# A change to a kernel

A Trainium2 kernel in raw Bass. Each change is traced through the code before it is run; then its result is given, and at the end why.

## The inputs

From the reference program:

~~~python
kernel_name = 'mk_perceiver_d4_seqx_r4_7a2e2a'
~~~

The reference program's inputs, by name, type and shape:

~~~text
x: float32 [8, 64, 256]
ctx_1024: float32 [8, 1601, 256]
mask_BxS2_if1: int32 [8, 1601]
L0_xattn_gamma_media: float32 [256]
L0_xattn_beta_media: float32 [256]
L0_xattn_gamma_lat: float32 [256]
L0_xattn_beta_lat: float32 [256]
L0_xattn_Wq: float32 [256, 1024]
L0_xattn_bq: float32 [1024]
L0_xattn_Wkv: float32 [256, 2048]
L0_xattn_bkv: float32 [2048]
L0_xattn_Wo: float32 [1024, 256]
L0_xattn_bo: float32 [256]
L0_attn_ln1_w: float32 [4, 256]
L0_attn_ln1_b: float32 [4, 256]
L0_attn_attn_w: float32 [4, 256, 768]
L0_attn_attn_b: float32 [4, 768]
L0_attn_aproj_w: float32 [4, 256, 256]
L0_attn_aproj_b: float32 [4, 256]
L0_attn_ln2_w: float32 [4, 256]
L0_attn_ln2_b: float32 [4, 256]
L0_attn_fc_w: float32 [4, 256, 1024]
L0_attn_fc_b: float32 [4, 1024]
L0_attn_mproj_w: float32 [4, 1024, 256]
L0_attn_mproj_b: float32 [4, 256]
L0_ffn_gate_w: float32 [256, 8]
L0_ffn_gate_b: float32 [8]
L0_ffn_sw1: float32 [1, 256, 512]
L0_ffn_sb1: float32 [1, 512]
L0_ffn_sw2: float32 [1, 256, 256]
L0_ffn_sb2: float32 [1, 256]
L0_ffn_rw1: float32 [8, 256, 512]
L0_ffn_rb1: float32 [8, 512]
L0_ffn_rw2: float32 [8, 256, 256]
L0_ffn_rb2: float32 [8, 256]
L1_xattn_Wq: float32 [256, 256]
L1_xattn_Wk: float32 [256, 256]
L1_xattn_Wv: float32 [256, 256]
L1_xattn_Wo: float32 [256, 256]
L1_attn_Wq: float32 [256, 256]
L1_attn_Wk: float32 [256, 64]
L1_attn_Wv: float32 [256, 64]
L1_attn_Wo: float32 [256, 256]
L1_ffn_router_kernel_DE: float32 [256, 8]
L1_ffn_kernel_gating_EDF: float32 [8, 256, 512]
L1_ffn_kernel_up_EDF: float32 [8, 256, 512]
L1_ffn_kernel_down_EFD: float32 [8, 512, 256]
L2_xattn_Wq: float32 [256, 256]
L2_xattn_Wo: float32 [256, 256]
L2_attn_Wq: float32 [256, 256]
L2_attn_Wk: float32 [256, 256]
L2_attn_Wv: float32 [256, 256]
L2_attn_Wff: float32 [256, 256]
L2_attn_bff: float32 [256]
L2_ffn_switch_w: float32 [256, 8]
L2_ffn_switch_b: float32 [8]
L2_ffn_w1: float32 [8, 256, 1024]
L2_ffn_b1: float32 [8, 1024]
L2_ffn_w2: float32 [8, 1024, 256]
L2_ffn_b2: float32 [8, 256]
L3_xattn_Wq: float32 [256, 256]
L3_xattn_bq: float32 [256]
L3_xattn_Wk: float32 [256, 256]
L3_xattn_bk: float32 [256]
L3_xattn_Wv: float32 [256, 256]
L3_xattn_bv: float32 [256]
L3_xattn_Wo: float32 [256, 256]
L3_xattn_bo: float32 [256]
L3_attn_Wd: float32 [2, 256, 64]
L3_attn_bd: float32 [2, 64]
L3_attn_Wi: float32 [2, 256, 64]
L3_attn_bi: float32 [2, 64]
L3_attn_A_log: float32 [2, 64]
L3_attn_Wo: float32 [2, 64, 256]
L3_attn_bo: float32 [2, 256]
L3_attn_Ws: float32 [2, 64, 256]
L3_attn_bs: float32 [2, 256]
L3_attn_gamma: float32 [256]
L3_attn_beta: float32 [256]
L3_ffn_rw: float32 [8, 256]
L3_ffn_rb: float32 [8]
L3_ffn_w1: float32 [8, 256, 1024]
L3_ffn_b1: float32 [8, 1024]
L3_ffn_w2: float32 [8, 1024, 256]
L3_ffn_b2: float32 [8, 256]
L3_ffn_sw1: float32 [256, 1024]
L3_ffn_sb1: float32 [1024]
L3_ffn_sw2: float32 [1024, 256]
L3_ffn_sb2: float32 [256]
~~~

## The kernel

This version passes the check below. Parts that the changes do not touch are left out, as marked.

~~~python
from contextlib import ExitStack
import numpy as np
import concourse.bass as bass
from concourse import mybir
F32 = mybir.dt.float32
F32R = mybir.dt.float32r
I32 = mybir.dt.int32
ALU = mybir.AluOpType
ACT = mybir.ActivationFunctionType
AX = mybir.AxisListType
ds = bass.ds
P = 128
B, S, D = 8, 64, 256
N = B * S
T = N // P
K2 = D // P
KEYS = 1601
FULL = KEYS // P
TAIL = KEYS - FULL * P
KT = FULL + 1
H0, DH0 = 8, 128
H = 16
HD = D // H
HG = P // HD
E = 8
LAYERS = 4
CAP = N // E
BLOCKED = -1e30
EPS = 1e-5
TWO_PI = float(2 * np.pi)
ROUND = 1.5 * 2 ** 23
CHUNK = 512
COLS = dict(g_media=2, b_media=2, g_lat=2, b_lat=2, bq0=8, bv0=8,
            ln1_w=8, ln1_b=8, ln2_w=8, ln2_b=8, fc_b=32,
            sw_b1=36, l2_b1=64, l3_b1=72, bq3=2, bk3=2, bv3=2, bo_scan=4, bs_scan=4, bq3_quads=4)
CONSTS = dict(ident=P, same_batch=P, causal=P, diff=P, head_of=HG, first_of=E, spectrum=2 * S, basis=2 * D,
              split9=E + 1, rest9=1, own_half=2 * HD, fold=S, stack=2 * HD, head_of4=4,
              head_of4_top=4, head_of4_end=4, sel_rows=32, sel_sums=32)
ROWS = dict(bo0=D, aproj_b=LAYERS * D, mproj_b=LAYERS * D, gate_b=E, switch_b=E, router_b=E, bff2=D, bo3=D)
def offsets(widths):
    at, out = 0, {}
    for name, w in widths.items():
        out[name] = (at, w)
        at += w
    return out, at
def program(nc, A, out):
    with ExitStack() as ctx:
        def sb(name, shape, dt=F32):
            return ctx.enter_context(nc.sbuf_tensor(name, shape, dt))
        def sem(name):
            return ctx.enter_context(nc.semaphore(name))
# ... lines 52 to 75 left out
        SCRATCH = 30700
        scratch_at = nc.sbuf_base
        scratch = sb("scratch", [P, SCRATCH])
        ROUNDED_AT, ROUNDED = 3368, 26624
# ... lines 80 to 82 left out
        ps = ctx.enter_context(nc.psum_tensor("ps", [P, 8, CHUNK], F32))
        def col(name, i=0, w=1):
            a = col_at[name][0]
            return cols[:, a + i:a + i + w]
        def dcol(name, i):
            return cols[:, ds(i + col_at[name][0], 1)]
        def const(name, rows_=P):
            a, w = const_at[name]
            return consts[0:rows_, a:a + w]
        def row(name, i=0, w=None):
            a, full = row_at[name]
            return rows[0:1, a + i:a + i + (w or full)]
# ... lines 95 to 109 left out
        THREE = (("hi", "hi"), ("hi", "lo"), ("lo", "hi"))
        ident = const("ident")
        one_row = ones[0:1, :]
        def bank(i, w=CHUNK, p=P):
            return ps[0:p, i, 0:w]
# ... lines 115 to 166 left out
        def ln_pe(pe, s, n, src):
            pe.wait_ge(stage_done, s)
            for t in range(T):
                pe.wait_ge(ln_norm, 4 * n + t + 1)
                for k in range(K2):
                    ins = pe.transpose(ps[:, 2 * (t // 2) + k, (t % 2) * P:(t % 2 + 1) * P],
                                       src[:, t, k * P:(k + 1) * P], ident)
                if t % 2:
                    ins.then_inc(ln_turned, 1)
        def own(v):
            return v.bitcast(F32)
        def ffn_load(sp, par, first, second, third):
            for dst, src in (first, second, third):
                sp.dma_start(dst, src).then_inc(ffn_w[par], 16)
# ... lines 181 to 199 left out
        def ffn_act(act, h0, func, bias, hidden):
            for j in range(8):
                act.wait_ge(hid_psum, h0 + j + 1)
                act.activation(hidden[:, j, :], bank(j % 4), func, bias=bias(j)).then_inc(hid_ready, 1)
        def ffn_dve(dve, c, acc):
            for t in range(T):
                dve.wait_ge(y_psum, 4 * c + t + 1)
                dve.tensor_tensor(acc[:, t, :], bank(4 + t, D), acc[:, t, :], ALU.add).then_inc(y_used, 1)
            dve.drain()
        MSEM = [sem("moe_" + n) for n in ("logits_psum", "shifted", "exp", "cw_ready", "cwT_psum", "cwT_ready",
# ... lines 210 to 243 left out
            def counts(self, e):
                return e + self.c0, self.nh * e + self.h0, self.nh * e + self.g0, e // 2 + self.loads0[e % 2] + 1
            def b1_col(self, e, j):
                return col(self.b1, e * self.nh * (2 if self.glu else 1) + j)
            def first_layer(self, e, part):
                return self.w1[e % 2][part][:, :, 0:self.width]
            def second_layer(self, e, part):
                return self.w2[e % 2][part][:, 0:self.nh, :]
            def sp(self, sp, sources):
                sp.wait_ge(y_psum, 4 * self.c0)
                for e in range(self.experts):
                    if e >= 2:
                        sp.wait_ge(self.w1_split, self.m0 + e - 1)
                        sp.wait_ge(self.w2_split, self.m0 + e - 1)
                    ffn_load(sp, e % 2, *sources(e, e % 2))
# ... lines 259 to 326 left out
            def act_weights(self, act, e):
                c, h, g, loads = self.counts(e)
                act.wait_ge(ffn_w[e % 2], 48 * loads)
                act.activation(self.first_layer(e, "hi"), w1[e % 2][:, :, 0:self.width], ACT.Copy)\
                    .then_inc(self.w1_high, 1)
                act.activation(self.second_layer(e, "hi"), w2[e % 2][:, 0:self.nh, :], ACT.Copy)\
                    .then_inc(self.w2_high, 1)
            def dve_weights(self, dve, e):
                dve.wait_ge(self.w1_high, self.m0 + e + 1)
                dve.tensor_tensor(self.first_layer(e, "lo"), w1[e % 2][:, :, 0:self.width],
                                  own(self.first_layer(e, "hi")), ALU.subtract).then_inc(self.w1_split, 1)
                dve.wait_ge(self.w2_high, self.m0 + e + 1)
                dve.tensor_tensor(self.second_layer(e, "lo"), w2[e % 2][:, 0:self.nh, :],
                                  own(self.second_layer(e, "hi")), ALU.subtract).then_inc(self.w2_split, 1)
# ... lines 341 to 359 left out
            def one_hot(self, dve, pr, mx, oh):
                dve.tensor_reduce(mx, pr, AX.X, ALU.max)
                dve.drain()
                dve.tensor_tensor(self.eq, pr, mx.unsqueeze(2).to_broadcast([P, T, E]), ALU.is_equal)
                dve.drain()
                dve.tensor_tensor(self.eq, self.eq, const("first_of").unsqueeze(1).to_broadcast([P, T, E]), ALU.mult)
                dve.drain()
                dve.tensor_reduce(self.t1[:, 0:T], self.eq, AX.X, ALU.max)
                dve.drain()
                dve.tensor_tensor(oh, self.eq, self.t1[:, 0:T].unsqueeze(2).to_broadcast([P, T, E]), ALU.is_equal)
                dve.drain()
# ... lines 371 to 489 left out
        LSEM = {n: sem("local_" + n) for n in (
# ... lines 491 to 493 left out
        class Local:
            def __init__(self, order, slot, loads, scale, mask, kvsrc, extra_mask=False, grouped=False, bo=None):
# ... lines 496 to 505 left out
                (self.src64, self.kvt, self.q, self.k, self.v, self.sm, self.pT, self.o, self.oT, self.mx, self.rs,
                 self.keysT, self.maskt, self.keyrow, self.raw, self.keyraw, self.kraw) = carve(
                    (K2, N), (K2, P), (K2, P), (K2, HG, P), (D,), (H, P), (H, P), (D,), (K2, P), (H,), (H,),
                    (T, D), (T, P), (N,), (K2, P), (N,), (K2, P))
                self.kvsrc = self.src64 if kvsrc is None else kvsrc
            def group(self, t, g):
                return 2 * t + (2 * self.t0 + g + 1)
            def pe(self, pe, s):
                W = wp[self.slot]
# ... lines 515 to 526 left out
                with pe.Fori(0, T) as t:
# ... lines 528 to 567 left out
                    for k in range(K2):
                        ins = pe.matmul(bank(1, D), self.oT[:, k, :], W[:, 3, k, :], start=(k == 0 and not self.bo),
                                        stop=(k == K2 - 1))
                    ins.then_inc(self.y_ps, 1)
# ... lines 572 to 594 left out
            def dve(self, dve, s):
# ... lines 596 to 617 left out
                with dve.Fori(0, T) as t:
                    dve.wait_ge(self.qk_psum, t + (self.t0 + 2))
                    for g in range(K2):
                        dve.tensor_tensor(self.k[:, g, :, :],
                                          ps[:, 0, D + g * P:D + (g + 1) * P].unsqueeze(1).to_broadcast([P, HG, P]),
                                          const("head_of").unsqueeze(2).to_broadcast([P, HG, P]), ALU.mult)\
                            .then_inc(self.k_ready, 1)
                    m = (self.maskt[:, ds(t, 1), :] if self.extra_mask else const(self.mask).unsqueeze(1))
                    for g in range(K2):
                        hs = slice(g * HG, (g + 1) * HG)
# ... lines 628 to 652 left out
        FSEM, CSEM = {}, {}
        def cross_sem(n):
            if n not in CSEM:
                CSEM[n] = sem("cross_" + n)
            return CSEM[n]
        class Flash:
            def __init__(self, name, nj, tiles):
                if name not in FSEM:
                    FSEM[name] = [sem(f"{name}_{n}") for n in ("scores_psum", "max_ready", "exp_done", "pT_psum",
                                                               "pT_by_act", "pT_by_dve", "o_psum", "o_taken",
                                                               "batch_done")]
                self.nj, self.tiles = nj, tiles
                self.keys = sum(tiles)
                self.chunks = [(c * CHUNK, min(CHUNK, self.keys - c * CHUNK)) for c in range(4)]
                self.turns = [range(c, min(c + 4, len(tiles))) for c in range(0, len(tiles), 4)]
                (self.s_psum, self.max_ready, self.exp_done, self.pT_psum, self.pT_act, self.pT_dve, self.o_psum,
                 self.o_taken, self.batch_done) = FSEM[name]
            def start(self, kt):
                return kt * P if kt < KT else KEYS
            def pe_turn(self, pe, J, p):
                for c, tiles in enumerate(self.turns):
                    if c != 3:
                        pe.wait_ge(self.exp_done, 3 * J + c + 4)
                    if c >= 2:
                        pe.wait_ge((self.pT_act, self.pT_dve)[c % 2], 2 * J + 1)
                    for i, kt in enumerate(tiles):
                        n = self.tiles[kt]
                        ins = pe.transpose(ps[0:n, 4 + c % 2, i * P:(i + 1) * P],
                                           p[:, self.start(kt):self.start(kt) + n], ident)
                    ins.then_inc(self.pT_psum, 1)
            def copy_turned(self, eng, copy, J, c, pT, done):
                tiles = self.turns[c]
                eng.wait_ge(self.pT_psum, 4 * J + c + 1)
                full = [kt for kt in tiles if self.tiles[kt] == P]
                if full:
                    ins = copy(pT[:, full[0]:full[-1] + 1, :],
                               ps[:, 4 + c % 2, 0:len(full) * P].rearrange("p (a b) -> p a b", b=P))
                for kt in tiles:
                    if self.tiles[kt] != P:
                        n, i = self.tiles[kt], kt - tiles[0]
                        ins = copy(pT[0:n, kt, :], ps[0:n, 4 + c % 2, i * P:(i + 1) * P])
                ins.then_inc(done, 1)
            def act_turn(self, act, J, pT):
                for c in (0, 2):
                    self.copy_turned(act, lambda o, i: act.activation(o, i, ACT.Copy), J, c, pT, self.pT_act)
            def dve_turn(self, dve, J, pT):
                for c in (1, 3):
                    self.copy_turned(dve, dve.tensor_copy, J, c, pT, self.pT_dve)
            def pe_wait_turned(self, pe, J, c):
                pe.wait_ge((self.pT_act, self.pT_dve)[c % 2], 2 * J + c // 2 + 1)
            def act_exp(self, act, J, p, negmax, den):
                act.wait_ge(self.max_ready, J + 1)
                flat = ps[:, 0:4, :].rearrange("p a b -> p (a b)")
                for g, (a, z) in enumerate(((0, CHUNK), (CHUNK, 2 * CHUNK), (2 * CHUNK, self.keys))):
                    act.activation(p[:, a:z], flat[:, a:z], ACT.Exp, bias=negmax, accum_out=den[:, g:g + 1])\
                        .then_inc(self.exp_done, 1)
            def dve_max(self, dve, J, part, negmax, which=range(4)):
                for c in which:
                    dve.wait_ge(self.s_psum, 4 * J + c + 1)
                    dve.tensor_reduce(part[:, c:c + 1], bank(c, self.chunks[c][1]), AX.X, ALU.max)
                if 3 in which:
                    dve.drain()
                    dve.tensor_reduce(negmax, part, AX.X, ALU.max, negate=True).then_inc(self.max_ready, 1)
            def dve_sums(self, dve, J, den, total, rden):
                dve.wait_ge(self.o_psum, J + 1)
                dve.tensor_reduce(total, den, AX.X, ALU.add)
                dve.drain()
                dve.reciprocal(rden, total)
                dve.drain()
        XSEM = {}
        class Cross:
            WIDE = KEYS + 1
            VH = HD + 1
            VW = H * (HD + 1)
            WIDTHS = [CHUNK, CHUNK, CHUNK, KEYS - 3 * CHUNK]
            TILES = [P] * FULL + [TAIL]
            TURNS = [range(c, min(c + 4, KT)) for c in range(0, KT, 4)]
            EXPS = ((0, CHUNK), (CHUNK, 2 * CHUNK), (2 * CHUNK, KEYS))
            def __init__(self, order, slot, loads, biased):
                self.order, self.slot, self.loads, self.biased = order, slot, loads, biased
                self.nj = H // 2
                names = ("weights_split", "q_psum", "q_split", "q_blocks", "ctx_loaded", "x_high", "x_low", "k_psum",
                         "k_high", "k_low", "v_psum", "v_kept", "s_psum", "max_ready", "exp_done", "pT_psum",
                         "pT_by_act", "pT_by_dve", "pv_psum", "pv_copied", "rows_psum", "rows_taken", "oT_final",
                         "y_psum", "v_ones")
                if not XSEM:
                    XSEM.update({n: sem("cross_" + n) for n in names})
                (self.w_ready, self.q_psum, self.q_ready, self.qbd_ready, self.loaded, self.x_hi, self.x_lo,
                 self.k_psum, self.k_hi, self.k_lo, self.v_psum, self.v_kept, self.s_psum, self.max_ready,
                 self.exp_done, self.pT_psum, self.pT_act, self.pT_dve, self.pv_psum, self.pv_copied,
                 self.rows_psum, self.rows_taken, self.oT_final, self.y_ps, self.v_ones) = (XSEM[n] for n in names)
                W = self.WIDE
# ... lines 745 to 764 left out
            def U(self, b):
                return B * self.order + b
            def span(self, c, kind):
                w = self.WIDTHS[c]
                return c * CHUNK, (w + 1 if kind == "k" and c == 3 else w)
            def slots(self, b, j):
                k = (b, 1, j) if j < 4 else (b + 1, 0, j - 4)
                v = ([(b, 5), (b, 6)], [], [], [(b + 1, 0)], [(b + 1, 1)], [(b + 1, 2)], [(b + 1, 3)], [(b + 1, 4)])[j]
                return k, v
            def pe_k(self, pe, b, m, c, into):
                a, w = self.span(c, "k")
                pe.wait_ge(self.x_lo, 4 * self.U(b) + c + 1)
                for n, (i, x_) in enumerate(THREE):
                    for k in range(K2):
                        ins = pe.matmul(bank(into, w), self.w[i][:, k, m * P:(m + 1) * P], self.xT[x_][:, k, a:a + w],
                                        start=(n == 0 and k == 0), stop=(n == 2 and k == K2 - 1))
                ins.then_inc(self.k_psum, 1)
            def pe_v(self, pe, b, i, into):
                for kt in range(2 * i, min(2 * i + 2, KT)):
                    n = self.TILES[kt]
                    for q, (x_, j) in enumerate(THREE):
                        for k in range(K2):
                            ins = pe.matmul(ps[0:n, into, (kt % 2) * D:(kt % 2 + 1) * D],
                                            self.xT[x_][:, k, kt * P:kt * P + n], self.w[j][:, K2 + k, :],
                                            start=(q == 0 and k == 0), stop=(q == 2 and k == K2 - 1))
                ins.then_inc(self.v_psum, 1)
            def pe_scores(self, pe, b, j):
                J, m, pair = self.nj * self.U(b) + j, j // 4, j % 4
                for c in range(4):
                    if J:
                        pe.wait_ge(self.exp_done, 3 * J - 2 + min(c, 2))
                    if pair == 0:
                        pe.wait_ge(self.k_lo, 8 * self.U(b) + 4 * m + c + 1)
                        pe.wait_ge(self.qbd_ready, 2 * self.U(b) + m + 1)
                    a, w = self.span(c, "k")
                    quad, at = 2 * m + pair // 2, (pair % 2) * 2 * S
                    keys = self.stacks[:, quad, a:a + w]
                    pe.matmul(bank(c, w), self.q_all[:, quad, at:at + 2 * S], keys, start=True, stop=False)
                    pe.matmul(bank(c, w), self.q_low[:, quad, at:at + 2 * S], keys, start=False, stop=True)\
                        .then_inc(self.s_psum, 1)
            def pe_turn(self, pe, J, turns):
                for c in turns:
                    pe.wait_ge(self.exp_done, 3 * J + min(c, 2) + 1)
                    if c == 2:
                        pe.wait_ge(self.pT_act, J + 1)
                    elif c == 3:
                        pe.wait_ge(self.pT_dve, 3 * J + 1)
                    elif J:
                        pe.wait_ge(self.pT_dve, 3 * J - 1 + c)
                    for i, kt in enumerate(self.TURNS[c]):
                        n = self.TILES[kt]
                        ins = pe.transpose(ps[0:n, 4 + c % 2, i * P:(i + 1) * P],
                                           self.p[J % 2][:, kt * P:kt * P + n], ident)
                    ins.then_inc(self.pT_psum, 1)
            def pe_pv(self, pe, b, j):
                J = self.nj * self.U(b) + j
                if j == 0 and self.U(b):
                    pe.wait_ge(self.rows_taken, self.U(b))
                pe.wait_ge(self.v_kept, 7 * self.U(b) + 7)
                v, pT = self.v[b % 2], self.pT[J % 2]
                for kt in range(KT):
                    if kt == 0:
                        pe.wait_ge(self.pT_act, J + 1)
                    elif kt % 4 == 0:
                        pe.wait_ge(self.pT_dve, 3 * J + kt // 4)
                    n = self.TILES[kt]
                    for hh in range(2):
                        at, h = 32 * (2 * (kt % 2) + hh), 2 * j + hh
                        ins = pe.matmul(ps[at:at + 32, 6, j * S:(j + 1) * S],
                                        v[0:n, kt * self.VW + h * self.VH:kt * self.VW + h * self.VH + 32],
                                        pT[0:n, kt, hh * S:(hh + 1) * S],
                                        start=(kt < 2), stop=(kt >= KT - 2))
                if j == self.nj - 1:
                    ins.then_inc(self.pv_psum, 1)
            def pe_rows(self, pe, b):
                pe.wait_ge(self.pv_copied, self.U(b) + 1)
                acc = self.acc.rearrange("p (g j q) -> p g j q", g=K2, j=4)
                for i, name in enumerate(("sel_rows", "sel_sums")):
                    for jj in range(4):
                        ins = pe.matmul(ps[32 * jj:32 * jj + 32, 6, i * 2 * S:(i + 1) * 2 * S], const(name),
                                        acc[:, :, jj, :], start=True, stop=True)
                ins.then_inc(self.rows_psum, 1)
            def pe(self, pe, s):
                W = wp[self.slot]
                pe.wait_ge(stage_done, s)
                pe.wait_ge(wp_loaded[self.slot], 64 * self.loads)
                for quad in range(4):
                    for half in range(2):
                        for k in range(K2):
                            ins = pe.matmul(ps[64 * half:64 * half + 64, quad, :],
                                            W[:, 0, k, quad * 64:(quad + 1) * 64], hT[:, k, :],
                                            start=(k == 0), stop=(k == K2 - 1))
                    ins.then_inc(self.q_psum, 1)
                pe.wait_ge(self.w_ready, self.order + 1)
                for c in range(4):
                    self.pe_k(pe, 0, 0, c, 4 + c)
                for i in range(5):
                    if i < 4:
                        pe.wait_ge(self.k_lo, 8 * self.U(0) + i + 1)
                    else:
                        pe.wait_ge(self.v_kept, 7 * self.U(0) + 1)
                    self.pe_v(pe, 0, i, 4 + i % 4)
                pe.wait_ge(self.q_ready, 4 * self.order + 4)
                for b in range(B):
                    u = self.U(b)
                    for j in range(self.nj):
                        k, v = self.slots(b, j)
                        J = self.nj * u + j
                        first = b == 0 and j == 0
                        self.pe_scores(pe, b, j)
                        if first:
                            pe.wait_ge(self.v_kept, 7 * u + 5)
                        else:
                            self.pe_turn(pe, J - 1, (0, 1))
                        if j == 1 and b:
                            self.pe_rows(pe, b - 1)
                        if k[0] < B:
                            nv = 7 * u + (5, 7, 7, 7, 8, 9, 10, 11)[j]
                            pe.wait_ge(self.v_kept, nv)
                            pe.wait_ge(self.k_lo, 8 * self.U(k[0]) + 4 * k[1] + k[2])
                            self.pe_k(pe, *k, 7)
                        if not first:
                            self.pe_turn(pe, J - 1, (2, 3))
                            self.pe_pv(pe, b if j else b - 1, (j - 1) % self.nj)
                        for vb, i in v:
                            if vb < B:
                                pe.wait_ge(self.k_lo, 8 * self.U(k[0]) + 4 * k[1] + k[2] + 1)
                                if i == 6:
                                    pe.wait_ge(self.v_kept, 7 * self.U(vb) + 6)
                                self.pe_v(pe, vb, i, 7)
                last = self.nj * self.U(B)
                self.pe_turn(pe, last - 1, range(4))
                self.pe_pv(pe, B - 1, self.nj - 1)
                self.pe_rows(pe, B - 1)
                pe.wait_ge(self.oT_final, self.order + 1)
                for t in range(T):
                    if self.biased:
                        pe.matmul(bank(t, D), one_row, row("bo3"), start=True, stop=False)
                    for k in range(K2):
                        ins = pe.matmul(bank(t, D), self.oT[:, k, t * P:(t + 1) * P], W[:, 3, k, :],
                                        start=(k == 0 and not self.biased), stop=(k == K2 - 1))
                    ins.then_inc(self.y_ps, 1)
            def sp(self, sp, s, ctxT):
                sp.wait_ge(stage_done, s)
                for b in range(B):
                    if self.U(b):
                        sp.wait_ge(self.x_lo, 4 * self.U(b))
                    for k in range(K2):
                        sp.dma_start(self.ctx[:, k, :], ctxT[b, k * P:(k + 1) * P, :]).then_inc(self.loaded, 16)
            def pool_x(self, pool, b):
                pool.wait_ge(self.loaded, 32 * self.U(b) + 32)
                for c in range(4):
                    if b:
                        pool.wait_ge(self.k_psum, 8 * self.U(b - 1) + 4 + c + 1)
                    a, w = self.span(c, "k")
                    pool.tensor_copy(self.xT["hi"][:, :, a:a + w], self.ctx[:, :, a:a + w]).then_inc(self.x_hi, 1)
# ... lines 921 to 954 left out
            def act_k(self, act, b, m, c, at):
                a, w = self.span(c, "k")
                act.wait_ge(self.k_psum, 8 * self.U(b) + 4 * m + c + 1)
                for half in range(2):
                    rows_ = slice(64 * half, 64 * half + 64)
                    o, i = self.stacks[rows_, 2 * m + half, a:a + w], ps[rows_, at, 0:w]
                    if self.biased:
                        ins = act.activation(o, i, ACT.Identity, bias=cols[rows_, self.bk(m)])
                    else:
                        ins = act.activation(o, i, ACT.Copy)
                ins.then_inc(self.k_hi, 1)
            def bk(self, m):
                a = col_at["bk3"][0] + m
                return slice(a, a + 1)
            def act_v(self, act, b, i, at):
                act.wait_ge(self.v_psum, 7 * self.U(b) + i + 1)
                act.wait_ge(self.v_ones, self.order + 1)
                heads = self.heads[b % 2]
                if i < 6:
                    ins = act.activation(heads[:, 2 * i:2 * i + 2, :, 0:HD],
                                         bank(at).rearrange("p (t h d) -> p t h d", t=2, d=HD), ACT.Copy)
                else:
                    ins = act.activation(heads[0:TAIL, 2 * i, :, 0:HD],
                                         bank(at, D, TAIL).rearrange("p (h d) -> p h d", d=HD), ACT.Copy)
                ins.then_inc(self.v_kept, 1)
            def turned(self, J, c):
                tiles, n = self.TURNS[c], self.TILES[self.TURNS[c][0]]
                return (self.pT[J % 2][0:n, tiles[0]:tiles[-1] + 1, :],
                        ps[0:n, 4 + c % 2, 0:len(tiles) * P].rearrange("p (a b) -> p a b", b=P))
            def act_turn(self, act, J):
                act.wait_ge(self.pT_psum, 4 * J + 1)
                o, i = self.turned(J, 0)
                act.activation(o, i, ACT.Copy).then_inc(self.pT_act, 1)
            def act_exp(self, act, J, g):
                a, z = self.EXPS[g]
                act.wait_ge(self.max_ready, J + 1)
                act.activation(self.p[J % 2][:, a:z], ps[:, 0:4, :].rearrange("p a b -> p (a b)")[:, a:z], ACT.Exp,
                               bias=self.st[:, J % 2:J % 2 + 1]).then_inc(self.exp_done, 1)
            def act_rows(self, act, b):
                act.wait_ge(self.pv_psum, self.U(b) + 1)
                act.activation(self.acc, bank(6), ACT.Copy).then_inc(self.pv_copied, 1)
            def act(self, act, s):
                act.wait_ge(stage_done, s)
                for c in range(4):
                    self.act_k(act, 0, 0, c, 4 + c)
                for i in range(5):
                    self.act_v(act, 0, i, 4 + i % 4)
                for b in range(B):
                    for j in range(self.nj):
                        k, v = self.slots(b, j)
                        J = self.nj * self.U(b) + j
                        if b or j:
                            self.act_turn(act, J - 1)
                        self.act_exp(act, J, 0)
                        self.act_exp(act, J, 1)
                        if k[0] < B:
                            self.act_k(act, *k, 7)
                        self.act_exp(act, J, 2)
                        if j == 0 and b:
                            self.act_rows(act, b - 1)
                        for vb, i in v:
                            if vb < B:
                                self.act_v(act, vb, i, 7)
                self.act_turn(act, self.nj * self.U(B) - 1)
                self.act_rows(act, B - 1)
            def dve_x(self, dve, b, c):
                a, w = self.span(c, "k")
                dve.wait_ge(self.x_hi, 4 * self.U(b) + c + 1)
                dve.tensor_tensor(self.xT["lo"][:, :, a:a + w], self.ctx[:, :, a:a + w],
                                  own(self.xT["hi"])[:, :, a:a + w], ALU.subtract).then_inc(self.x_lo, 1)
            def dve_k(self, dve, b, m, c, at):
                a, w = self.span(c, "k")
                dve.wait_ge(self.k_hi, 8 * self.U(b) + 4 * m + c + 1)
                for half in range(2):
                    rows_, other = slice(64 * half, 64 * half + 64), slice(64 - 64 * half, 128 - 64 * half)
                    high = own(self.stacks)[rows_, 2 * m + half, a:a + w]
                    o, i = self.stacks[other, 2 * m + half, a:a + w], ps[rows_, at, 0:w]
                    if self.biased:
                        ins = dve.scalar_tensor_tensor(out=o, in0=i, scalar=cols[rows_, self.bk(m)], in1=high,
                                                       op0=ALU.add, op1=ALU.subtract)
                    else:
                        ins = dve.tensor_tensor(o, i, high, ALU.subtract)
                ins.then_inc(self.k_lo, 1)
            def dve_max(self, dve, J):
                part = self.st[:, 4 + 4 * (J % 2):8 + 4 * (J % 2)]
                for c in range(4):
                    dve.wait_ge(self.s_psum, 4 * J + c + 1)
                    dve.tensor_reduce(part[:, c:c + 1], bank(c, self.WIDTHS[c]), AX.X, ALU.max)
                dve.drain()
                dve.tensor_reduce(self.st[:, J % 2:J % 2 + 1], part, AX.X, ALU.max, negate=True)\
                    .then_inc(self.max_ready, 1)
            def dve_turn(self, dve, J, c):
                dve.wait_ge(self.pT_psum, 4 * J + c + 1)
                o, i = self.turned(J, c)
                dve.tensor_copy(o, i).then_inc(self.pT_dve, 1)
            def dve_rows(self, dve, b):
                dve.wait_ge(self.rows_psum, self.U(b) + 1)
                dve.reciprocal(self.rden, bank(6)[:, 2 * S:4 * S])
                dve.drain()
                dve.tensor_tensor(self.oT[:, :, b * S:(b + 1) * S],
                                  bank(6)[:, 0:2 * S].rearrange("p (g q) -> p g q", g=K2),
                                  self.rden.rearrange("p (g q) -> p g q", g=K2), ALU.mult).then_inc(self.rows_taken, 1)
            def dve(self, dve, s):
# ... lines 1058 to 1060 left out
                for quad in range(4):
                    dve.wait_ge(self.q_psum, 4 * self.order + quad + 1)
                    qf = self.acc
                    if self.biased:
                        dve.tensor_scalar(qf, bank(quad), col("bq3_quads", quad), HD ** -0.5, ALU.add, ALU.mult)
                    else:
                        dve.tensor_scalar(qf, bank(quad), HD ** -0.5, None, ALU.mult)
                    dve.drain()
# ... lines 1069 to 1074 left out
                for b in range(B):
                    for j in range(self.nj):
                        k, v = self.slots(b, j)
                        J = self.nj * self.U(b) + j
                        self.dve_max(dve, J)
                        if j == 1 and b:
                            self.dve_rows(dve, b - 1)
                        if b or j:
                            for c in (1, 2, 3):
                                self.dve_turn(dve, J - 1, c)
                        if k[0] < B:
                            self.dve_k(dve, *k, 7)
                        if 1 <= j <= 4 and b + 1 < B:
                            self.dve_x(dve, b + 1, j - 1)
                for c in (1, 2, 3):
# ... lines 1090 to 1100 left out
        class First(Flash):
# ... lines 1102 to 1124 left out
            def sp(self, sp, ctx_rows):
                sp.dma_start(self.wq[:, :, :], A["Wq0"].rearrange("(k p) n -> p k n", p=P)).then_inc(x0_loaded, 16)
                sp.dma_start(self.wkT[:, :, :], A["Wk0T"].rearrange("(h p) n -> p h n", p=P)).then_inc(x0_loaded, 16)
                sp.dma_start(self.gb[:, 0, :], A["g_media_row"].to_broadcast([P, D])).then_inc(self.bcast, 16)
                sp.dma_start(self.gb[:, 1, :], A["b_media_row"].to_broadcast([P, D])).then_inc(self.bcast, 16)
                with sp.Fori(0, B) as b:
                    sp.wait_ge(self.kv_ready, b + 1)
                    sp.dma_start(self.ctx[:, 0:FULL, :],
                                 ctx_rows[b, 0:FULL * P, :].rearrange("(t p) d -> p t d", p=P)).then_inc(ctx_loaded, 16)
                    sp.dma_start(self.ctx[0:TAIL, FULL, :], ctx_rows[b, FULL * P:KEYS, :]).then_inc(ctx_loaded, 16)
                sp.dma_start(self.wv[:, :, :], A["Wv0"].rearrange("(k p) n -> p k n", p=P)).then_inc(x0_loaded, 16)
                sp.dma_start(self.wo[:, :, :], A["Wo0"].rearrange("(h p) n -> p h n", p=P)).then_inc(x0_loaded, 16)
# ... lines 1137 to 1149 left out
            def pe(self, pe, s):
# ... lines 1151 to 1165 left out
                with pe.Fori(0, B) as b:
                    pe.wait_ge(self.batch_done, b + 1)
                    pe.wait_ge(self.norm, b + 1)
                    for f in range(K2):
                        for c in range(4):
                            for i, kt in enumerate(self.turns[c][0:4 if c < 3 else 1]):
                                n = self.tiles[kt]
                                ins = pe.transpose(ps[:, 4 * f + c, i * P:i * P + n],
                                                   self.ctx[0:n, kt, f * P:(f + 1) * P], ident[0:n, 0:n])
# ... lines 1175 to 1183 left out
                    for j in range(self.nj + 1):
                        if j < self.nj:
                            J = self.nj * b + j
# ... lines 1187 to 1193 left out
                        if j:
                            J = self.nj * b + (j - 1)
                            self.pe_turn(pe, J, self.p[(j - 1) % 2])
                            if j == 1:
                                pe.wait_ge(self.kv_ready, b + 2)
                            pe.wait_ge(self.o_taken, J + 1)
                            for c, tiles in enumerate(self.turns):
                                self.pe_wait_turned(pe, J, c)
                                for kt in tiles:
                                    n = self.tiles[kt]
                                    ins = pe.matmul(bank(6 + (j - 1) % 2, D), self.pT[0:n, kt, :], self.kv[0:n, kt, :],
                                                    start=(kt == 0), stop=(kt == KT))
# ... lines 1206 to 1225 left out
            def act(self, act, s):
                act.wait_ge(stage_done, s)
                self.act_std(act, 0)
                for i in range(K2 * H0):
                    act.wait_ge(self.qp_psum, i + 1)
                    act.activation(self.qp_all[:, i // H0, i % H0, :], bank(i % H0), ACT.Copy).then_inc(self.qp_copied, 1)
                act.drain()
                with act.Fori(0, B - 1) as b:
                    self.act_batch(act, b, True)
                self.act_batch(act, B - 1, False)
            def act_std(self, act, b):
                act.wait_ge(self.var, b + 1)
                act.activation(ln_sd[:, :], ln_ve[:, :], ACT.Sqrt).then_inc(self.std, 1)
            def act_batch(self, act, b, more):
# ... lines 1240 to 1245 left out
                for j in range(self.nj + 1):
                    if j:
                        self.act_turn(act, self.nj * b + (j - 1), self.pT)
                    if j < self.nj:
                        q = j % 2
                        self.act_exp(act, self.nj * b + j, self.p[q], self.st[:, q:q + 1],
                                     self.st[:, 4 + 3 * q:7 + 3 * q])
                    if j == 2 and more:
                        self.act_std(act, b + 1)
            def dve(self, dve, s):
# ... lines 1256 to 1273 left out
            def dve_stats(self, dve, b):
                dve.wait_ge(ctx_loaded, 32 * b + 32)
                for kt in range(KT):
                    n = self.tiles[kt]
                    dve.bn_stats(ln_st[0:n, kt, :], self.ctx[0:n, kt, :])
                dve.drain()
                for kt in range(KT):
                    n = self.tiles[kt]
                    dve.bn_aggr(ln_mv[0:n, kt, :], ln_st[0:n, kt, :])
                dve.drain()
                dve.tensor_scalar(ln_ve[:, :], ln_mv[:, :, 1], EPS, None, ALU.add).then_inc(self.var, 1)
            def dve_norm(self, dve, b):
                dve.wait_ge(self.std, b + 1)
                dve.reciprocal(ln_rs[:, :], ln_sd[:, :])
                dve.drain()
                for kt in range(KT):
                    n = self.tiles[kt]
                    dve.tensor_scalar(self.ctx[0:n, kt, :], self.ctx[0:n, kt, :], ln_mv[0:n, kt, 0:1],
                                      ln_rs[0:n, kt:kt + 1], ALU.subtract, ALU.mult)
                dve.drain().then_inc(self.norm, 1)
# ... lines 1294 to 1321 left out
        class Quat:
            def __init__(self):
# ... lines 1324 to 1329 left out
                TD = T * D
# ... lines 1331 to 1338 left out
            def sp(self, sp, s0):
                sp.wait_ge(stage_done, s0)
                for l in range(LAYERS):
                    sp.wait_ge(stage_done, 4 * l + (s0 - 2))
                    sp.dma_start(self.aw, A["attn_w"][l, :, :].rearrange("(k p) n -> p k n", p=P)).then_inc(lw_loaded, 16)
                    sp.dma_start(self.pw, A["aproj_w"][l, :, :].rearrange("(k p) n -> p k n", p=P)).then_inc(lw_loaded, 16)
                    sp.dma_start(self.ab, A["attn_b"][ds(l, 1), :].to_broadcast([P, 3 * D])).then_inc(lw_loaded, 16)
                    sp.wait_ge(y_psum, 4 * l + 4)
                    fc = A["fc_w"][l, :, :].rearrange("(k p) n -> p k n", p=P)
                    ffn_load(sp, 0, (w1[0][:, 0, :], fc[:, 0, :]), (w1[0][:, 1, :], fc[:, 1, :]),
                             (w2[0][:, :, :], A["mproj_w"][l, :, :].rearrange("(k p) n -> p k n", p=P)))
# ... lines 1350 to 1418 left out
            def pool(self, pool, l):
                pool.wait_ge(self.rolled, l + 1)
                pool.wait_ge(self.diff_ready, 3 * l + 2)
                self.combine(pool, self.pr[:, 3, :], self.TERMS[3][0:2], self.ptmp)
                pool.wait_ge(self.cos_ready, 3 * l + 2)
                self.combine(pool, self.pr[:, 3, :], self.TERMS[3][2:], self.ptmp, more=True)
                pool.wait_ge(self.cos_ready, 3 * l + 3)
                pool.tensor_tensor(self.pr[:, 3, :], self.pr[:, 3, :], self.v[:, 3, :], ALU.mult)
                pool.drain()
                self.combine(pool, self.half2, self.TERMS[2][2:], self.ptmp)
                pool.drain().then_inc(self.p3_ready, 1)
            TERMS = {0: ((0, 0, 1), (1, 1, -1), (2, 2, -1), (3, 3, -1)),
# ... lines 1431 to 1433 left out
            def combine(self, eng, total, terms, tmp, more=False):
                for n, (i, j, sign) in enumerate(terms):
                    eng.tensor_tensor(tmp if n or more else total, self.q[:, i, :], self.k[:, j, :], ALU.mult)
                    eng.drain()
                    if n or more:
                        eng.tensor_tensor(total, total, tmp, ALU.add if sign > 0 else ALU.subtract)
                        eng.drain()
# ... lines 1441 to 1494 left out
        class Scan:
            NS = 64
            def __init__(self):
                (self.loaded, self.z_psum, self.l_ready, self.d_ready, self.decay_ready, self.hs_ready, self.y_ps,
                 self.hid_next, self.out_psum, self.asp) = (
                    sem(f"scan_{n}") for n in ("loaded", "z_psum", "log_ready", "delta_ready", "decay_ready",
                                               "states_ready", "y_psum", "hidden_ready", "out_psum", "a_log_ready"))
                (self.win, self.wout, self.small, self.z, self.az, self.delta, self.decay, self.drive, self.hs,
                 self.cs, self.hid, self.sa) = carve((4 * K2, self.NS), (4, D), (6,), (N,), (N,), (N,), (N,), (N,),
                                                     (N,), (K2, B), (K2, N), (8,))
            def sp(self, sp, s):
                sp.wait_ge(stage_done, s)
                for l in range(2):
                    for i, name in enumerate(("Wd", "Wi")):
                        a = (2 * l + i) * K2
                        sp.dma_start(self.win[:, a:a + K2, :], A[name][l, :, :].rearrange("(k p) n -> p k n", p=P))\
                            .then_inc(self.loaded, 16)
                    for i, name in enumerate(("Wos", "Wss")):
                        sp.dma_start(self.wout[0:self.NS, 2 * l + i, :], A[name][l, :, :]).then_inc(self.loaded, 16)
                sp.dma_start(self.small[0:self.NS, :], A["scan_small"]).then_inc(self.loaded, 16)
# ... lines 1515 to 1602 left out
        first = First()
# ... lines 1604 to 1616 left out
        QUAT_END = QUAT + 4 * LAYERS
        (LN_D, MOE0, LN_E, CROSS1, LN_F, SELF1, LN_G, MOE1, LN_H, CROSS2, LN_I, SELF2, LN_J, MOE2, LN_K, CROSS3,
         LN_L, SCAN, LN_M, MOE3, END) = range(QUAT_END + 1, QUAT_END + 22)
        NL = 3 + 2 * LAYERS
# ... lines 1621 to 1635 left out
            def attention_weights(slot, names):
                for i, name in enumerate(names):
                    dst = wp[slot][:, i, :, :]
                    sp.dma_start(dst, A[name].rearrange("(k p) n -> p k n", p=P)).then_inc(wp_loaded[slot], 16)
# ... lines 1640 to 1643 left out
            def shared_then_routed(e, par):
                w = A["w1_l0"][e, :, :].rearrange("(k p) n -> p k n", p=P)
                return ((w1[par][:, 0, 0:512], w[:, 0, :]), (w1[par][:, 1, 0:512], w[:, 1, :]),
                        (w2[par][:, 0:2, :], A["w2_l0"][e, :, :].rearrange("(k p) n -> p k n", p=P)))
            def gate_up_down(e, par):
                return ((w1[par][:, :, 0:512], A["gate_l1"][e, :, :].rearrange("(k p) n -> p k n", p=P)),
                        (w1[par][:, :, 512:1024], A["up_l1"][e, :, :].rearrange("(k p) n -> p k n", p=P)),
                        (w2[par][:, 0:4, :], A["down_l1"][e, :, :].rearrange("(k p) n -> p k n", p=P)))
            def wide(a, b):
                def sources(e, par):
                    w = A[a][e, :, :].rearrange("(k p) n -> p k n", p=P)
                    return ((w1[par][:, 0, :], w[:, 0, :]), (w1[par][:, 1, :], w[:, 1, :]),
                            (w2[par][:, :, :], A[b][e, :, :].rearrange("(k p) n -> p k n", p=P)))
                return sources
# ... lines 1658 to 1679 left out
        def _(pool):
            pool.drain().then_inc(first.kv_ready, 1)
            pool.memset(ones[:, :], 1.0)
            pool.memset(half_pi[:, :], float(np.pi / 2))
            pool.memset(ln_mv[:, :, :], 0.0)
            pool.drain().then_inc(ones_ready, 1)
            first.pool(pool)
            for l in range(LAYERS):
                quat.pool(pool, l)
            cross2.pool(pool, CROSS2)
            cross3.pool(pool, CROSS3)
        @block.tensor
        def _(pe):
            pe.drain().then_inc(first.turned, 8)
            pe.drain().then_inc(y_psum, 4)
            pe.wait_ge(inputs_loaded, 128)
# ... lines 1696 to 1712 left out
        def _(act):
            act.drain().then_inc(first.exp_done, 3)
            act.wait_ge(inputs_loaded, 128)
            act.wait_ge(ones_ready, 1)
# ... lines 1717 to 1761 left out
def shape_constants():
# ... lines 1763 to 1770 left out
    c["first_of"] = np.tile(np.arange(E, 0, -1), (P, 1))
# ... lines 1772 to 1796 left out
def kernel(**inputs):
    import concourse.bacc as bacc
    from concourse.bass_utils import run_bass_kernel_spmd as run
    I = {k: np.asarray(v) for k, v in inputs.items()}
    def down(v):
        return v.reshape(-1, P).T
    c = {"g_media": I["L0_xattn_gamma_media"], "b_media": I["L0_xattn_beta_media"], "g_lat": I["L0_xattn_gamma_lat"],
# ... lines 1804 to 1810 left out
         "bq3_quads": np.tile(I["L3_xattn_bq"].reshape(4, 64), (1, 2))}
# ... lines 1812 to 1848 left out
    for name, a in arrays.items():
        a = np.ascontiguousarray(a)
        feed["in_" + name] = a
        A[name] = nc.dram_tensor("in_" + name, a.shape, mybir.dt.from_np(a.dtype), kind="ExternalInput").ap()
    out = nc.dram_tensor("out", (N, D), F32, kind="ExternalOutput").ap()
# ... lines 1854 to 1857 left out
~~~

## The check

Each version is built for the chip and then run in the instruction-level simulator with its race detector on. The run must end, and the outputs must be finite and agree with the reference within bounds. A version can fail by a data race, a semaphore race, a deadlock, NaN or inf, wrong values, a read of memory that it has not written, or a refusal by the build. The simulator fills memory that was never written with NaN and refuses most reads of bytes that still belong to an earlier tile.

## Change 1, to the kernel above

~~~diff
--- before.py
+++ after.py
@@ -788,9 +788,9 @@
                                             self.xT[x_][:, k, kt * P:kt * P + n], self.w[j][:, K2 + k, :],
                                             start=(q == 0 and k == 0), stop=(q == 2 and k == K2 - 1))
                 ins.then_inc(self.v_psum, 1)
-            def pe_scores(self, pe, b, j):
+            def pe_scores(self, pe, b, j, which):
                 J, m, pair = self.nj * self.U(b) + j, j // 4, j % 4
-                for c in range(4):
+                for c in which:
                     if J:
                         pe.wait_ge(self.exp_done, 3 * J - 2 + min(c, 2))
                     if pair == 0:
@@ -805,15 +805,15 @@
             def pe_turn(self, pe, J, turns):
                 for c in turns:
                     pe.wait_ge(self.exp_done, 3 * J + min(c, 2) + 1)
-                    if c == 2:
+                    if c == 1:
                         pe.wait_ge(self.pT_act, J + 1)
-                    elif c == 3:
-                        pe.wait_ge(self.pT_dve, 3 * J + 1)
+                    elif c:
+                        pe.wait_ge(self.pT_dve, 3 * J + c - 1)
                     elif J:
-                        pe.wait_ge(self.pT_dve, 3 * J - 1 + c)
+                        pe.wait_ge(self.pT_dve, 3 * J)
                     for i, kt in enumerate(self.TURNS[c]):
                         n = self.TILES[kt]
-                        ins = pe.transpose(ps[0:n, 4 + c % 2, i * P:(i + 1) * P],
+                        ins = pe.transpose(ps[0:n, 4, i * P:(i + 1) * P],
                                            self.p[J % 2][:, kt * P:kt * P + n], ident)
                     ins.then_inc(self.pT_psum, 1)
             def pe_pv(self, pe, b, j):
@@ -858,40 +858,39 @@
                 pe.wait_ge(self.w_ready, self.order + 1)
                 for c in range(4):
                     self.pe_k(pe, 0, 0, c, 4 + c)
-                for i in range(5):
-                    if i < 4:
-                        pe.wait_ge(self.k_lo, 8 * self.U(0) + i + 1)
-                    else:
-                        pe.wait_ge(self.v_kept, 7 * self.U(0) + 1)
-                    self.pe_v(pe, 0, i, 4 + i % 4)
+                for i in range(4):
+                    pe.wait_ge(self.k_lo, 8 * self.U(0) + i + 1)
+                    self.pe_v(pe, 0, i, 4 + i)
+                pe.wait_ge(self.v_kept, 7 * self.U(0) + 2)
+                self.pe_v(pe, 0, 4, 5)
+                pe.wait_ge(self.v_kept, 7 * self.U(0) + 4)
                 pe.wait_ge(self.q_ready, 4 * self.order + 4)
                 for b in range(B):
                     u = self.U(b)
                     for j in range(self.nj):
                         k, v = self.slots(b, j)
                         J = self.nj * u + j
-                        first = b == 0 and j == 0
-                        self.pe_scores(pe, b, j)
-                        if first:
-                            pe.wait_ge(self.v_kept, 7 * u + 5)
-                        else:
-                            self.pe_turn(pe, J - 1, (0, 1))
+                        later = b or j
+                        self.pe_scores(pe, b, j, (0, 1))
+                        if later:
+                            self.pe_turn(pe, J - 1, (0,))
+                        self.pe_scores(pe, b, j, (2, 3))
+                        if later:
+                            self.pe_turn(pe, J - 1, (1,))
                         if j == 1 and b:
                             self.pe_rows(pe, b - 1)
                         if k[0] < B:
-                            nv = 7 * u + (5, 7, 7, 7, 8, 9, 10, 11)[j]
-                            pe.wait_ge(self.v_kept, nv)
                             pe.wait_ge(self.k_lo, 8 * self.U(k[0]) + 4 * k[1] + k[2])
                             self.pe_k(pe, *k, 7)
-                        if not first:
-                            self.pe_turn(pe, J - 1, (2, 3))
-                            self.pe_pv(pe, b if j else b - 1, (j - 1) % self.nj)
+                        if later:
+                            self.pe_turn(pe, J - 1, (2,))
                         for vb, i in v:
                             if vb < B:
-                                pe.wait_ge(self.k_lo, 8 * self.U(k[0]) + 4 * k[1] + k[2] + 1)
-                                if i == 6:
-                                    pe.wait_ge(self.v_kept, 7 * self.U(vb) + 6)
-                                self.pe_v(pe, vb, i, 7)
+                                pe.wait_ge(self.v_kept, 7 * self.U(vb) + i)
+                                self.pe_v(pe, vb, i, 5)
+                        if later:
+                            self.pe_turn(pe, J - 1, (3,))
+                            self.pe_pv(pe, b if j else b - 1, (j - 1) % self.nj)
                 last = self.nj * self.U(B)
                 self.pe_turn(pe, last - 1, range(4))
                 self.pe_pv(pe, B - 1, self.nj - 1)
@@ -980,7 +979,7 @@
             def turned(self, J, c):
                 tiles, n = self.TURNS[c], self.TILES[self.TURNS[c][0]]
                 return (self.pT[J % 2][0:n, tiles[0]:tiles[-1] + 1, :],
-                        ps[0:n, 4 + c % 2, 0:len(tiles) * P].rearrange("p (a b) -> p a b", b=P))
+                        ps[0:n, 4, 0:len(tiles) * P].rearrange("p (a b) -> p a b", b=P))
             def act_turn(self, act, J):
                 act.wait_ge(self.pT_psum, 4 * J + 1)
                 o, i = self.turned(J, 0)
@@ -998,7 +997,7 @@
                 for c in range(4):
                     self.act_k(act, 0, 0, c, 4 + c)
                 for i in range(5):
-                    self.act_v(act, 0, i, 4 + i % 4)
+                    self.act_v(act, 0, i, (4, 5, 6, 7, 5)[i])
                 for b in range(B):
                     for j in range(self.nj):
                         k, v = self.slots(b, j)
@@ -1014,7 +1013,7 @@
                             self.act_rows(act, b - 1)
                         for vb, i in v:
                             if vb < B:
-                                self.act_v(act, vb, i, 7)
+                                self.act_v(act, vb, i, 5)
                 self.act_turn(act, self.nj * self.U(B) - 1)
                 self.act_rows(act, B - 1)
             def dve_x(self, dve, b, c):
~~~

### Trace

1. The diff, in order.
- `pe_scores` takes `which`, the score chunks (banks 0-3), with the `exp_done`, `k_lo` and `qbd_ready` waits unchanged.
- `pe_turn`: every transpose turn goes to bank 4 instead of 4 and 5; the `pT_act`/`pT_dve` waits change.
- `pe` prologue: V groups 0-3 go to banks 4-7, group 4 to bank 5, with waits of 2 and then 4 on `v_kept`.
- `pe` loop: scores (0,1), turn 0, scores (2,3), turn 1, rows, K into bank 7, turn 2, V into bank 5, turn 3, then `pe_pv`. The `nv` wait, the `k_lo ... + 1` wait and the `7 * u + 5` wait go; V gets `v_kept >= 7*U(vb)+i`.
- `turned`: ACT and DVE read bank 4.
- `act`: prologue banks `(4, 5, 6, 7, 5)`; loop V reads bank 5.

2. Does single bank 4 keep each turn behind the copy of the turn before it? Copies are turn 0 on ACT (`pT_act`, one per J) and turns 1, 2, 3 on DVE (`pT_dve`, three per J). For J=5: turn 0 waits for `pT_dve >= 15`, all of J=4. Turn 1 waits for `pT_act >= 6`, copy 0 of J=5. Turn 2 waits for `pT_dve >= 16`, and turn 3 for 17. Each is the copy just before it. At J=0 turn 0 has no copy wait, but bank 4 last held V group 0, and `pe.wait_ge(self.v_kept, 7 * self.U(0) + 4)` covers it. Writer and readers agree on bank 4.

3. Prologue, order 0. V groups 0-3 wait for `k_lo` 1 to 4, so K chunks 0-3 are out of banks 4-7. Group 4 enters bank 5 after `v_kept >= 2`, which is group 1 leaving bank 5; ACT reads group 4 at bank 5. Bank 7 (group 3) is free at `v_kept >= 4`, before the loop's first K. Group 4 may still be in bank 5, and the first V write there, (0,5), waits for `v_kept >= 5`. These close.

4. Bank 7 now carries only K in the loop. At b=0, j=0, `k` is (0,1,0) and the wait is `k_lo >= 4`; at j=5 with b=0 it is (1,0,1), wait `k_lo >= 9`, i.e. chunk (1,0,0) subtracted by DVE. ACT's read precedes, because `dve_k` waits for `k_hi`. The `nv` wait guarded V in bank 7, which no longer happens.

5. Does the removed `k_lo ... + 1` wait leave V reading `xT` early? The sensitive place is j=3, where V is (b+1,0), reading columns 0-255 of batch b+1, while K is still of batch b. `dve_x(b+1, 0)` runs in DVE trip j=1. PE has just passed turn 2 of J-1, which waited for `pT_dve >= 3(J-1)+1`; that increment comes from `dve_turn(J-1, 1)` in DVE trip j=3, later in the strict FIFO of VectorE. The removed wait rested on a later DVE instruction in the same manner. For j=4..7, V groups 1-4 use chunks 0, 1, 1, 2, and `pe_k` has waited for `x_lo` of chunks 0, 1, 2, 3. Groups 5 and 6 at j=0 follow chunk 3's wait. No early read is found.

6. Can the split scores block? At trip J, PE issues scores 0-3 by turn 1. ACT runs `act_turn(J-1)`, fed by turn 0, before the exps; turn 0 precedes scores (2,3), which need the exps of J-1 and, at `pair == 0`, `k_lo` and `qbd_ready`. DVE needs all four scores, then makes `max_ready`, then copies turn 1. At j=1, `dve_rows(b-1)` precedes DVE's turn copy, while PE issues `pe_rows` before turn 2, which needs that copy. No cycle there.

7. The moved `pe_pv`. In the old order, `pe_pv(b-1, 7)` came before the V loop of trip (b, 0). Now the V loop comes first. Is anything in the V loop waiting for ACT work that itself needs `pe_pv`? ACT's order in trip j=0, b>0 is: `act_turn`, exp 0, exp 1, `act_k`, exp 2, then `if j == 0 and b: self.act_rows(act, b - 1)`, and only after that `act_v` for (b,5) and (b,6). `act_rows` begins with `act.wait_ge(self.pv_psum, self.U(b) + 1)`.

8. Numbers for order 0. At b=0, j=0, `act_rows` is skipped. PE: (0,5) waits for 5, (0,6) waits for 6; ACT copies group 5 and delivers it. Nothing blocks. Trips j=1, 2 have no V; at j=3, (1,0) waits for `v_kept >= 7`, delivered by group 6. j=4..7 wait for 8, 9, 10, 11, each delivered in the preceding ACT trip.

9. Trip b=1, j=0, J=8, `v` = [(1,5), (1,6)]. PE issues scores, turns 0 and 1 of J=7, K (1,1,0), turn 2. V (1,5): `v_kept >= 12`, the count after group 4 of batch 1 (7+5), reached in trip (0,7). It runs and raises `v_psum`. V (1,6): `pe.wait_ge(self.v_kept, 7 * self.U(vb) + i)` wants 13, which takes `act_v(1, 5)`.
ACT, after exp 2 of J=8, stands in `act_rows(0)` waiting for `pv_psum >= 1`. That first increment comes from `pe_pv(0, 7)` under `if j == self.nj - 1`, which PE issues after turn 3, after the V loop. `v_kept` stays at 12 and `pv_psum` at 0.

10. Could something else raise either? The only printed increments are `act_v` for `v_kept` and `pe_pv` for `pv_psum`. The rest of `__init__` and lines 921-954 are left out. The passing version's waits (`7 * u + 5` after five groups, `U(b) + 1` for rows) fit counts starting at zero. ACT's hunks leave `act_rows` before `act_v`, and PE takes its waits in program order. The cycle is therefore PE at V (1,6) -> ACT `act_v(1,5)` -> ACT `act_rows(0)` -> PE `pe_pv(0,7)` -> PE.

11. Remaining place: bank 6. Its prologue V group 2 is covered by `v_kept >= 4`; the PV and rows waits are unchanged. Operands keep their engines and shapes.

12. Ranking: bank reuse and the dropped `k_lo` wait close. The cycle in steps 9-10 depends on no timing and is met in the second batch of the first cross stage. The forecast is a deadlock.

Verdict before the run: it deadlocks (chance of passing: 3 in 100).

### Result

The version deadlocked.

~~~text
DeadlockException: Deadlock detected!
simulate(): machine quiescent with 34 timeline(s) still parked — deadlock:
  core 0 I-18657: parked on SemWait { wait: SyncWait { sync_type: semaphore, id: 224, ant_name: Some("cross_pv_psum"), wait_mode: sem_ge_imm, wait_value: Some(1), wait_reg: None }, receive_overhead_ns: 8 }
  core 0 I-23026: parked on SemWait { wait: SyncWait { sync_type: semaphore, id: 221, ant_name: Some("cross_pT_psum"), wait_mode: sem_ge_imm, wait_value: Some(32), wait_reg: None }, receive_overhead_ns: 7 }
  core 0 I-233: parked on SemWait { wait: SyncWait { sync_type: semaphore, id: 212, ant_name: Some("cross_x_low"), wait_mode: sem_ge_imm, wait_value: Some(12), wait_reg: None }, receive_overhead_ns: 0 }
[cut]
~~~

## Trying a fix

Step 9 found this cycle. The parked wait for `cross_pv_psum` at 1 is ACT in `act_rows(act, 0)`, and `cross_pT_psum` at 32 is DVE in `dve_turn(dve, 7, 3)`. `cross_x_low` at 12 fits `sp` before batch 3. The list is cut. `act_rows` must follow the V copies, as `pe_pv` now does.

~~~diff
--- before.py
+++ after.py
@@ -1010,9 +1010,9 @@
                             self.act_k(act, *k, 7)
                         self.act_exp(act, J, 2)
-                        if j == 0 and b:
-                            self.act_rows(act, b - 1)
                         for vb, i in v:
                             if vb < B:
                                 self.act_v(act, vb, i, 5)
+                        if j == 0 and b:
+                            self.act_rows(act, b - 1)
                 self.act_turn(act, self.nj * self.U(B) - 1)
                 self.act_rows(act, B - 1)
~~~

At J=8, `act_v(1, 5)` now brings `v_kept` to 13 before ACT asks for `pv_psum`, so PE passes V (1,6), turn 3 and `pe_pv(0, 7)`. `pe_rows` in trip j=1 still waits for `pv_copied`, and the two batches' V buffers alternate, so the later rows copy overwrites nothing needed. Counts are unchanged. The remaining risk is a race in the new bank reuse or the dropped `k_lo` wait, which the deadlock could have hidden; the recount finds none. Chance of passing: 88 in 100.

The patched version passed the check.

The pass confirms that the cycle is gone and that no race it hid appears in the simulator; the patched version was not run on a chip. The patch cures the fault and keeps PE's new order and banks; the rows copy only starts after two V copies. One reason in the forecast is off: `act_rows` writes `self.acc`, not a V buffer. Putting turn 3 and `pe_pv` before the V loop would also break this cycle (not run), but takes back part of the change. Moving `pe_pv` alone would not serve, because it waits for DVE's copy of turn 3.

## Why change 1 failed

A semaphore wait can be met only if the engine that raises it can reach the increment without needing the waiter's later instructions. PE and ACT each take their waits in program order, as printed. Before the change the same ACT order was safe, because PE issued `pe_pv` ahead of the V loop. A chip would hang too (not run): the code's waits cannot be met, and the Trainium skill's "Debugging Trainium Hangs" names unsatisfiable semaphore waits as a usual cause.

The trace in hindsight. The forecast was right. Step 9 decided it, and step 7 found the place by asking what ACT needs before the V copies. The recount agrees: 7 + 5 = 12, 7 + 6 = 13, and for J=5 the turns wait for 15, 6, 16 and 17. Step 10 relied on left-out `__init__` lines and lines 921-954 holding no other increment; the result bears that out for `pv_psum`. The printed part of the message does not show PE's wait for `v_kept`, which is read from the code. DVE parked on turn 3 of J=7 fits PE standing in the V loop before that turn. The pass of the patched version fits the closings of bank reuse and of the dropped `k_lo` wait in the simulator.

To carry over. When a producer call is moved behind a loop that waits on another engine, list that engine's program order up to the awaited increment and check that nothing in it waits for the moved call, including branches such as `if j == 0 and b` that first run in a later batch.
